# Five-layer heterogeneous graph transformer with relation-typed attention over gathered edges

A Trainium2 kernel in raw Bass, and a series of changes to it. Each change is traced through the code, then its result is given.

Each of `L` = 5 layers runs three phases, `project_`, `edges_` and `output_`, and `end_phase` makes all five engines meet between them. In `project_`, 49 node tiles pass through a double-buffered chain: GpSimd fills `staged`, PE transposes it into banks 0 and 1, the vector engine masks it by node type into `hmT`, PE forms K, V and Q in banks 2 and 3, and the scalar engine copies them to `kvT` and `qn`. `products` then multiplies K and V of each head by the relation matrices into banks 4 to 7, and the results go through `tab` to the DRAM `table`, with K scaled by `priw`. In `edges_`, GpSimd gathers table rows into a ring of 16 slots, and one-hot matmuls expand Q and sum the weighted messages per node tile; `output_` applies `wa` and updates `h`. Counting semaphores, whose awaited values mostly grow with layer and with tile or edge step, order the handovers.

## The inputs

The reference program's inputs, by name, type and shape:

~~~text
x: float32 [6250, 128]
src: int32 [100000]
dst: int32 [100000]
edge_type_6: int32 [100000]
node_type_3: int32 [6250]
L0_gnn_Wk: float32 [5, 3, 128, 128]
L0_gnn_Wq: float32 [5, 3, 128, 128]
L0_gnn_Wv: float32 [5, 3, 128, 128]
L0_gnn_Wa: float32 [5, 3, 128, 128]
L0_gnn_rel_pri: float32 [5, 4, 6]
L0_gnn_rel_att: float32 [5, 4, 6, 32, 32]
L0_gnn_rel_msg: float32 [5, 4, 6, 32, 32]
L0_gnn_skip: float32 [5, 3]
~~~

## The kernel

This version passes the check below. Parts that the changes do not touch are left out, as marked.

~~~python
from contextlib import ExitStack
import concourse.bass as bass
from concourse import mybir
F32 = mybir.dt.float32
BF16 = mybir.dt.bfloat16
I32 = mybir.dt.int32
ALU = mybir.AluOpType
ACT = mybir.ActivationFunctionType
AX = mybir.AxisListType.X
P = 128
N, E, D, H, HD = 6250, 100000, 128, 4, 32
NT, ET, L = 3, 6, 5
TILES = -(-N // P)
LAST = N - (TILES - 1) * P
CHUNKS = -(-E // P)
CB = -(-CHUNKS // P)
STEPS = CHUNKS + TILES - 1
QUADS = -(-STEPS // 4)
SP_ = 4 * QUADS
BS, BQ = 32, 8
BLOCKS = QUADS // BQ
assert BLOCKS * BQ == QUADS and BS * H == P and BS == 4 * BQ
RING = 2 * BQ
LAG = BQ + 4
ITERS = (QUADS - 2 * RING) // RING
assert QUADS == 2 * RING + ITERS * RING
TU = 8
TITERS = (TILES - 1 - 2 * TU) // TU
assert TILES == 2 * TU + TITERS * TU + 1
ROW = 2 * D
AW = D + H
BIG = 1.5e38
NO_DST = 30000.0
EPS = 1e-5
R4 = D // 32
def gnn(nc, x, src, dst, etype, ntype, Wk, Wq, Wv, Wa, pri, att, msg, skip, out):
    table = nc.dram_tensor("table", (TILES * P * ET, ROW), F32, kind="Internal").ap()
    table_tiles = table.rearrange("(t p e) c -> t p (e c)", p=P, e=ET)
    with ExitStack() as ctx:
        def sb(name, shape, dt=F32):
            return ctx.enter_context(nc.sbuf_tensor(name, shape, dt))
        def sem(name):
            return ctx.enter_context(nc.semaphore(name))
        ps = ctx.enter_context(nc.psum_tensor("ps", [P, 8, 512], F32))
# ... lines 45 to 103 left out
        def carve(*shape):
            n = 1
            for v in shape:
                n *= v
            v = flat[:, off[0]:off[0] + n]
            off[0] += n
            assert off[0] <= RING * 4 * ROW
            return v
        tab = carve(2, ET * ROW).rearrange("p (b e c) -> p b e c", b=2, e=ET)
        hmT = carve(2, NT * D).rearrange("p (b t c) -> p b t c", b=2, t=NT)
        kvT = carve(2, 2 * D).rearrange("p (b t c) -> p b t c", b=2, t=2)
        staged = carve(2, D).rearrange("p (b c) -> p b c", b=2)
        aggT = carve(2, D).rearrange("p (b c) -> p b c", b=2)
        rden = carve(TILES, H).rearrange("p (t c) -> p t c", c=H)
        share = carve(TILES, NT).rearrange("p (t c) -> p t c", c=NT)
        type_row = carve(TILES, P)
        s_load = sem("graph_loaded")
        s_x = sem("x_loaded")
        s_pool0 = sem("constants_ready")
        s_pre = sem("prepare_dve")
        s_prepe = sem("prepare_pe")
        s_w = sem("weights_loaded")
        s_wa = sem("wa_loaded")
        s_phase = sem("phase_ends")
        s_held = sem("waits_held")
        s_types = sem("types_loaded")
        s_hm = sem("staged_ready")
        s_tr = sem("transposed")
        s_hmT = sem("masked_transposed")
        s_kvq = sem("kvq_done")
        s_kvT = sem("kv_copied")
        s_qn = sem("q_copied")
        s_tabp = sem("table_products")
        s_tab01 = sem("table_heads_01")
        s_tab23 = sem("table_heads_23")
        s_tabk23 = sem("table_heads_23_scaled")
        s_tabst = [sem(f"table_stored{i}") for i in range(2)]
        s_hn = sem("denominators_ready")
        s_g = sem("wa_product")
        s_h = sem("h_updated")
        s_gath = [sem(f"gathered{i}") for i in range(RING)]
        s_idx = sem("indices_ready")
        s_oh = [sem(f"onehot_ready{i}") for i in range(2)]
        s_ohp = sem("onehot_transposed")
        s_ohT = sem("onehot_copied")
        s_qe = sem("q_expanded")
        s_dot = sem("dots_done")
        s_wm = sem("weighted_ready")
        s_ohf = sem("onehot32_ready")
        s_agg = sem("summed")
        s_add = sem("accumulated")
# ... lines 155 to 159 left out
        def positions(eng, body):
            for k in range(RING):
                body(k, k, 0, k // BQ)
            with eng.Fori(0, ITERS) as it:
                for k in range(RING):
                    body(it * RING + (RING + k), k, it + 1, it * 2 + (2 + k // BQ))
            for q in range(QUADS - RING, QUADS + LAG + 1):
                body(q, q % RING, q // RING, q // BQ)
        def tiles(eng, body):
            for k in range(TU):
                body(k, k % 2, k // 2)
            with eng.Fori(0, TITERS) as it:
                for k in range(TU):
                    body(it * TU + (TU + k), k % 2, it * (TU // 2) + (TU + k) // 2)
            for k in range(TILES - TU - 1, TILES):
                body(k, k % 2, k // 2)
        def stores_before(l, b, pair):
            return (l * (TILES - TILES // 2 if b == 0 else TILES // 2) + pair) * 16
        def at(i, n=1):
            return bass.ds(i, n)
        def tiles_of(q, engine):
            _, ts = nc.values_load_multi_w_load_instructions(
                tile_of[0:1, at(4 * q, 4)], engines=[engine], min_val=0, max_val=TILES - 1,
                skip_runtime_bounds_check_because="a step's tile counts the tiles 1..TILES-1 that began before it")
            return ts
        def is_first(v, n=1):
            return isinstance(v, int) and v < n
        def beyond(v, total=QUADS):
            return isinstance(v, int) and v >= total
        def summed(q):
            a = q - LAG
            return None if is_first(a, 0) or beyond(a) else a
        def piece(slot, n):
            k = slot % BQ
            return (None, None) if k > 3 or is_first(n) or beyond(n - 1, BLOCKS) else (k, n - 1)
        def is_last(v, total):
            return isinstance(v, int) and v == total - 1
        def hold(eng, semaphore, value):
            eng.wait_ge(semaphore, value)
            eng.sem_inc(s_held, 1)
        def end_phase(eng, number):
            eng.drain().then_inc(s_phase, 1)
            hold(eng, s_phase, 5 * number)
        PER = 3
        def number(l, k):
            return 2 + l * PER + k
        def layers(eng, edges_, output_, project_, last=None):
            end_phase(eng, 1)
            project_(0, 0)
            end_phase(eng, 2)
            def one(l):
                edges_(l)
                end_phase(eng, number(l, 1))
                output_(l)
                end_phase(eng, number(l, 2))
            with eng.Fori(0, L - 1) as l:
                one(l)
                project_(l + 1, 1)
                end_phase(eng, number(l, 3))
            one(L - 1)
            if last:
                last()
        def tr_base(l, out_):
            return l * (2 * TILES) + (TILES if out_ else 0)
        SM = 4
# ... lines 225 to 231 left out
        def prep_arrays():
            return ((dst_f.rearrange("p (k c) -> p k c", k=CB), 0),
                    (idx_f.rearrange("p (k c) -> p k c", k=CB), 1))
        def prep_sel(kb):
            return flat[:, 1024 + kb * SP_:1024 + (kb + 1) * SP_]
        def prep_dst():
            return step_dst
        block = ctx.enter_context(nc.Block())
        @block.sync
        def _(sp):
# ... lines 242 to 256 left out
            sp.dma_start(nt_raw[:, 0:TILES - 1],
                         ntype[0:(TILES - 1) * P].rearrange("(t p) -> p t", p=P),
                         allow_slow_non_contiguous=True).then_inc(s_load, 16)
            sp.dma_start(nt_raw[0:LAST, TILES - 1:TILES],
                         ntype[(TILES - 1) * P:N].rearrange("(p t) -> p t", t=1)).then_inc(s_load, 16)
# ... lines 262 to 267 left out
            def weights(l):
                for w, d in ((wk, Wk), (wq, Wq), (wv, Wv)):
                    for r in range(R4):
                        sp.dma_start(w[32 * r:32 * r + 32, :, :],
                                     d[at(l), :, r:D:R4, :].rearrange("l t i o -> (l i) t o")).then_inc(s_w, 16)
                for hh in range(H):
                    a, b = HD * hh, HD * hh + HD
                    for w, d in ((attw, att), (msgw, msg)):
                        sp.dma_start(w[a:b, :, :],
                                     d[at(l), hh, :, :, :].rearrange("l t i o -> (l i) t o")).then_inc(s_w, 16)
                sp.dma_start(priw[:], pri[at(l), :, :].broadcast_to((P, H, ET))).then_inc(s_w, 16)
            WN = 16 * (3 * R4 + 2 * H + 1)
            def wa_load(l):
                for r in range(R4):
                    sp.dma_start(wa[32 * r:32 * r + 32, :, :],
                                 Wa[at(l), :, r:D:R4, :].rearrange("l t i o -> (l i) t o")).then_inc(s_wa, 16)
            def types_load():
                whole = (TILES - 1) * P
                sp.dma_start(type_row[:, 0:whole].bitcast(I32),
                             ntype[0:whole].rearrange("(o n) -> o n", o=1).broadcast_to((P, whole))
                             ).then_inc(s_types, 16)
                sp.dma_start(type_row[:, whole:N].bitcast(I32),
                             ntype[whole:N].rearrange("(o n) -> o n", o=1).broadcast_to((P, LAST))
                             ).then_inc(s_types, 16)
            def edges_(l):
                wa_load(l)
                hold(sp, s_wa, l * (16 * R4) + 16 * R4)
                if not isinstance(l, int):
                    weights(l + 1)
                    hold(sp, s_w, l * WN + 2 * WN)
            def output_(l):
                if not isinstance(l, int):
                    types_load()
            def project_(l, later):
                if not later:
                    types_load()
                def body(t, b, pair):
                    hold(sp, s_tab01, l * TILES + t + 1)
                    hold(sp, s_tabk23, l * TILES + t + 1)
                    sp.dma_start(table_tiles[at(t), :, :].rearrange("t p c -> (t p) c"),
                                 tab[:, b].rearrange("p e c -> p (e c)")).then_inc(s_tabst[b], 16)
                tiles(sp, body)
                for b in range(2):
                    n = TILES - TILES // 2 if b == 0 else TILES // 2
                    hold(sp, s_tabst[b], l * (n * 16) + n * 16)
            sp.wait_ge(s_pool0, 3)
            weights(0)
            sp.wait_ge(s_w, WN)
            def last():
                xin = flat[:, 0:TILES * D].rearrange("p (t c) -> p t c", t=TILES)
                sp.dma_start(xin[:, 0:TILES - 1, :],
                             x[0:(TILES - 1) * P, :].rearrange("(t p) c -> p t c", p=P)).then_inc(s_x, 16)
                sp.dma_start(xin[0:LAST, TILES - 1, :], x[(TILES - 1) * P:N, :]).then_inc(s_x, 16)
                sp.wait_ge(s_h, L * TILES + 1)
                sp.dma_start(out[0:(TILES - 1) * P, :].rearrange("(t p) c -> p t c", p=P),
                             h[:, 0:TILES - 1, :]).then_inc(s_out, 16)
                sp.dma_start(out[(TILES - 1) * P:N, :], h[0:LAST, TILES - 1, :]).then_inc(s_out, 16)
                sp.wait_ge(s_out, 32)
            layers(sp, edges_, output_, project_, last)
        @block.gpsimd
        def _(pool):
# ... lines 329 to 346 left out
            def edges_(l):
                def body(q, slot, use, n):
                    if beyond(q):
                        return
                    if not is_first(q, RING):
                        hold(pool, s_wm, l * QUADS + q - (RING - 1))
                    half = slot // BQ
                    if is_first(q):
                        pool.tensor_copy(idx_now[:], idx[:, 0:2 * BS].rearrange("p (a c) -> p a c", a=2))
                        pool.drain()
                    if slot % BQ == 0 and not is_first(q, RING):
                        hold(pool, s_idx, l * (BLOCKS - 2) + n - 1)
                    for j in range(4):
                        c = 4 * (slot % BQ) + j
                        pool.indirect_dma_start(
                            out=rows[:, slot, j, :], out_offset=None, in_=table,
                            in_offset=bass.IndirectOffsetOnAxis(ap=idx_now[:, half, c:c + 1], axis=0)
                        ).then_inc(s_gath[slot], 16)
                positions(pool, body)
            def output_(l):
                hold(pool, s_hn, l + 1)
                def body(t, b, pair):
                    if not is_first(t, 2):
                        hold(pool, s_tr, tr_base(l, 1) + t - 1)
                    pool.tensor_tensor(staged[:, b, :].rearrange("p (r h c) -> p h c r", r=R4, h=H),
                                       acc[:, at(t), 0:D].rearrange("p a (h c r) -> p (a h) c r", h=H, r=R4),
                                       rden[:, at(t), :].rearrange("p a (h c r) -> p (a h) c r", c=1, r=1
                                                                   ).broadcast_to((P, H, HD // R4, R4)), ALU.mult)
                    pool.drain().then_inc(s_hm, 1)
                tiles(pool, body)
            def project_(l, later):
                def scaled(t, b):
                    hold(pool, s_tab23, l * TILES + t + 1)
                    k23 = tab[:, b, :, 2 * HD:4 * HD].rearrange("p e (h c) -> p h e c", h=2)
                    pool.tensor_tensor(k23, k23,
                                       priw[:, 2:4, :].rearrange("p h (e c) -> p h e c", c=1
                                                                 ).broadcast_to((P, 2, ET, HD)), ALU.mult)
                    pool.drain().then_inc(s_tabk23, 1)
                def body(t, b, pair):
                    if not is_first(t, 2):
                        hold(pool, s_tr, tr_base(l, 0) + t - 1)
                    pool.tensor_copy(staged[:, b, :].rearrange("p (r i) -> p r i", r=R4),
                                     h[:, at(t), :].rearrange("p a (i r) -> p r (a i)", r=R4))
                    pool.drain().then_inc(s_hm, 1)
                    if not is_first(t, 2):
                        scaled(t - 2, b)
                    if is_last(t, TILES):
                        scaled(t - 1, 1 - b)
                        scaled(t, b)
                tiles(pool, body)
            layers(pool, edges_, output_, project_)
        @block.tensor
        def _(pe):
            cnt = prod[:, 0, 0:TILES]
            pe.wait_ge(s_pre, 1)
            pe.matmul(ps[0:TILES - 1, 0, 0:1], cnt[:, 1:TILES], ones[:, 0:1], start=True,
                      stop=True).then_inc(s_prepe, 1)
            pe.wait_ge(s_pre, 2)
            below = wmsg[:].rearrange("p a b c -> p (a b c)")[0:TILES - 1, 0:SP_]
            for k in range(2):
                last = pe.matmul(ps[:, k, 0:SP_ // 2], ones[0:TILES - 1, :],
                                 below[:, k * (SP_ // 2):(k + 1) * (SP_ // 2)], start=True, stop=True)
            last.then_inc(s_prepe, 1)
            pe.wait_ge(s_pre, 3)
            for a, (arr, _) in enumerate(prep_arrays()):
                for k in range(2):
                    for kb in range(CB):
# ... lines 414 to 419 left out
            for e in range(2):
                for k in range(2):
                    last = pe.matmul(ps[0:4, 2 * e + k, 0:SP_ // 2], pick[:, e, :],
                                     dsts[:, k * (SP_ // 2):(k + 1) * (SP_ // 2)], start=True, stop=True)
            last.then_inc(s_prepe, 1)
            for a, v in enumerate((acc_, qn)):
                pe.wait_ge(s_pre, 5 + a)
                v = v[:].rearrange("p t c -> p (t c)")
                for n in range(BLOCKS):
                    pe.transpose(psf[:, n * P:(n + 1) * P], v[:, n * P:(n + 1) * P], ident[:])
                if a == 0:
                    pe.matmul(ps[:, 7, 0:BLOCKS], prod[:, 1, P:2 * P], dloc[:, 0:BLOCKS * BS:BS], start=True, stop=True)
                pe.drain().then_inc(s_prepe, 1)
            def project_(l, later):
                def go(t, b):
                    if not is_first(t, 2):
                        pe.wait_ge(s_hmT, tr_base(l, 0) + t - 1)
                    pe.wait_ge(s_hm, tr_base(l, 0) + t + 1)
                    pe.transpose(ps[:, b, 0:P], staged[:, b, :], ident[:]).then_inc(s_tr, 1)
                def products(t, b):
                    o = 1 - b
                    pe.wait_ge(s_kvT, l * TILES + t)
                    if not is_first(t, 2):
                        pe.wait_ge(s_tab01, l * TILES + t - 1)
                        pe.wait_ge(s_tab23, l * TILES + t - 1)
                    for a, w in enumerate((attw, msgw)):
                        for hh in range(H):
                            last = pe.matmul(ps[:, 4 + hh, a * ET * HD:(a + 1) * ET * HD],
                                             kvT[HD * hh:HD * hh + HD, o, a, :],
                                             w[HD * hh:HD * hh + HD, :, :].rearrange("p e c -> p (e c)"),
                                             start=True, stop=True)
                    last.then_inc(s_tabp, 1)
                def body(t, b, pair):
                    if is_first(t):
                        go(0, 0)
                    if not is_last(t, TILES):
                        go(t + 1, 1 - b)
                    pe.wait_ge(s_hmT, tr_base(l, 0) + t + 1)
                    if not is_first(t, 2):
                        pe.wait_ge(s_kvT, l * TILES + t - 1)
                        pe.wait_ge(s_qn, l * TILES + t - 1)
                    for a, w in enumerate((wk, wv)):
                        for t3 in range(NT):
                            pe.matmul(ps[:, 2 + b, a * P:(a + 1) * P], w[:, t3, :], hmT[:, b, t3, :],
                                      start=(t3 == 0), stop=(t3 == NT - 1))
                    for t3 in range(NT):
                        last = pe.matmul(ps[:, 2 + b, 2 * P:3 * P], hmT[:, b, t3, :], wq[:, t3, :],
                                         start=(t3 == 0), stop=(t3 == NT - 1))
                    last.then_inc(s_kvq, 1)
                    if not is_first(t):
                        products(t, b)
                    if is_last(t, TILES):
                        products(t + 1, 1 - b)
                tiles(pe, body)
            def output_(l):
                def go(t, b):
                    if not is_first(t, 2):
                        pe.wait_ge(s_hmT, tr_base(l, 1) + t - 1)
                    pe.wait_ge(s_hm, tr_base(l, 1) + t + 1)
                    pe.transpose(ps[:, b, 0:P], staged[:, b, :], ident[:]).then_inc(s_tr, 1)
                def body(t, b, pair):
                    if is_first(t):
                        go(0, 0)
                    if not is_last(t, TILES):
                        go(t + 1, 1 - b)
                    pe.wait_ge(s_hmT, tr_base(l, 1) + t + 1)
                    if not is_first(t, 2):
                        pe.wait_ge(s_h, l * TILES + t - 1)
                    pe.matmul(ps[:, 2 + b, 0:NT * D], aggT[:, b, :], wa[:].rearrange("p t c -> p (t c)"),
                              start=True, stop=True).then_inc(s_g, 1)
                tiles(pe, body)
            def edges_(l):
                def turn_onehot(q, b, pair):
                    pe.wait_ge(s_oh[b], l * (QUADS // 2) + pair + 1)
                    if not is_first(q):
                        pe.wait_ge(s_ohT, l * QUADS + q)
                    pb = ps[:, 0, :].bitcast(BF16)
                    for j in range(4):
                        last = pe.transpose(pb[:, j * P:(j + 1) * P], oh[:, b, j, :], identb[:])
                    last.then_inc(s_ohp, 1)
                def softmax_piece(k, n, par):
# ... lines 501 to 506 left out
                    if k == 1:
                        hold(pe, s_smd, g + 1)
                        pe.matmul(ps[0:H, 1, 0:2 * BS], same_head[:], ends[:].rearrange("p e s -> p (e s)"),
                                  start=True, stop=True).then_inc(s_smp, 1)
                    if k == 2:
                        hold(pe, s_smd, g + 2)
                        pe.matmul(ps[:, 1, 2 * BS:4 * BS], same_headT[:], carry[:].rearrange("p e s -> p (e s)"),
                                  start=True, stop=True).then_inc(s_smp, 1)
                    if k == 3:
                        hold(pe, s_sme, l * BLOCKS + n + 1)
                        pe.transpose(ps[:, 1, P:2 * P], aT[:], ident[:])
                        pe.matmul(ps[:, 1, 2 * P:2 * P + H], ones[0:H, :], fade4[:, 1, :],
                                  start=True, stop=True).then_inc(s_smp, 1)
                def body(q, slot, use, n):
                    b = slot % 2
                    if is_first(q):
                        turn_onehot(0, 0, 0)
                    if not beyond(q + 1):
                        turn_onehot(q + 1, 1 - b, use * (RING // 2) + (slot + 1) // 2)
                    if not beyond(q):
                        ts = tiles_of(q, mybir.EngineType.PE)
                        pe.wait_ge(s_ohT, l * QUADS + q + 1)
                        if not is_first(q, 2):
                            pe.wait_ge(s_dot, l * QUADS + q - 1)
                        for j in range(4):
                            last = pe.matmul(ps[:, 2 + b, j * P:(j + 1) * P], ohT[:, b, j, :],
                                             qn[:, at(ts[j]), :].rearrange("p a c -> p (a c)"),
                                             start=True, stop=True)
                        last.then_inc(s_qe, 1)
                    a = summed(q)
                    if a is not None:
                        ta = tiles_of(a, mybir.EngineType.PE)
                        pe.wait_ge(s_ohf, l * QUADS + a + 1)
                        pe.wait_ge(s_wm, l * QUADS + a + 1)
                        if not is_first(a, 2):
                            pe.wait_ge(s_add, l * QUADS + a - 1)
                        for i in range(2):
                            bank = ps[:, 4 + 2 * b + i, :]
                            pe.matmul(bank[:, AW:2 * AW], identb[:], zeros[:], start=True, stop=True)
                            pe.matmul(bank[:, 0:AW], ohf[:, b, 2 * i, :], wmsg[:, b, 2 * i, :],
                                      start=False, stop=True, skip_group_check=True)
                            on = nc.s_assert_within(
                                ta[2 * i + 1] - ta[2 * i], 0, 1,
                                skip_runtime_bounds_check_because="a step moves on by one tile at most")
                            last = pe.matmul(bank[:, at(on * AW, AW)],
                                             ohf[:, b, 2 * i + 1, :], wmsg[:, b, 2 * i + 1, :],
                                             start=False, stop=True, skip_group_check=True)
                        last.then_inc(s_agg, 1)
                    k, m = piece(slot, n)
                    if k is not None:
                        softmax_piece(k, m, 1 - slot // BQ)
                positions(pe, body)
            layers(pe, edges_, output_, project_)
        @block.scalar
        def _(act):
            def project_(l, later):
                def v_half(t, b, pair):
                    act.wait_ge(s_tabp, l * TILES + t + 1)
                    if not is_first(t, 2):
                        act.wait_ge(s_tabst[b], stores_before(l, b, pair))
                    for a in range(2):
                        last = act.copy(tab[:, b, :, a * D + 2 * HD:a * D + 4 * HD].rearrange("p e (h c) -> p h e c", h=2),
                                        ps[:, 6:8, a * ET * HD:(a + 1) * ET * HD].rearrange("p h (e c) -> p h e c", e=ET))
                    last.then_inc(s_tab23, 1)
                def body(t, b, pair):
                    act.wait_ge(s_kvq, l * TILES + t + 1)
                    if not is_first(t, 2):
                        act.wait_ge(s_tabp, l * TILES + t - 1)
                    act.copy(kvT[:, b].rearrange("p a c -> p (a c)"), ps[:, 2 + b, 0:2 * P]).then_inc(s_kvT, 1)
                    act.copy(qn[:, at(t), :].rearrange("p a c -> p (a c)"),
                             ps[:, 2 + b, 2 * P:3 * P]).then_inc(s_qn, 1)
                    if not is_first(t):
                        v_half(t - 1, 1 - b, pair - 1 + b)
                    if is_last(t, TILES):
                        v_half(t, b, pair)
                tiles(act, body)
            def output_(l):
                def body(t, b, pair):
                    act.wait_ge(s_tr, tr_base(l, 1) + t + 1)
                    if not is_first(t, 2):
                        act.wait_ge(s_g, l * TILES + t - 1)
                    act.copy(aggT[:, b, :], ps[:, b, 0:P]).then_inc(s_hmT, 1)
                tiles(act, body)
            def edges_(l):
                squares = prod[:, 1, :].bitcast(BF16).rearrange("p (u c) -> p u c", u=2)
                def onehot(out_, q, b, turn, used=None):
                    if isinstance(q, int):
                        act.drain()
                    for j in range(4):
                        act.activation(squares[:, turn % 2, j * P:(j + 1) * P], iota_n[:], ACT.Square,
                                       bias=dloc[:, at(4 * q + j)], scale=-1.0)
                    act.drain()
                    if used is not None:
                        act.wait_ge(s_agg, used)
                    return act.activation(out_[:, b].rearrange("p s c -> p (s c)"), squares[:, turn % 2, :],
                                          ACT.Relu, bias=ones[:, 0:1], scale=-1.0)
                def body(q, slot, use, n):
                    b = slot % 2
                    turn = 3 * (slot // 2)
                    if is_first(q):
                        onehot(oh, 0, 0, 1).then_inc(s_oh[0], 1)
                    if not beyond(q):
                        act.wait_ge(s_ohp, l * QUADS + q + 1)
                        if not is_first(q, 2):
                            act.wait_ge(s_qe, l * QUADS + q - 1)
                        act.copy(ohT[:, b].rearrange("p s c -> p (s c)"),
                                 ps[:, 0, :].bitcast(BF16)[:, 0:4 * P]).then_inc(s_ohT, 1)
                    k, m = piece(slot, n)
                    if k == 3:
                        act.wait_ge(s_smd, l * (SM * BLOCKS) + SM * m + 3)
                        act.activation(fade4[:, 1, :], fade4[:, 0, :], ACT.Exp)
                        act.activation(aT[:], aT[:], ACT.Exp).then_inc(s_sme, 1)
                    if b == 0 and not beyond(q + 2):
                        onehot(oh, q + 2, b, turn).then_inc(s_oh[b], 1)
                    a = summed(q + 1)
                    if a is not None:
                        onehot(ohf, a, 1 - b, turn + 1 + b, None if is_first(a, 2) else l * QUADS + a - 1).then_inc(s_ohf, 1)
                positions(act, body)
            act.wait_ge(s_load, 16 * 12)
            act.activation(beta[:, :, 0:NT], alpha[:, :, 0:NT], ACT.Exp, scale=-1.0).then_inc(s_act, 1)
            def last():
                act.wait_ge(s_smd, L * SM * BLOCKS + 1)
                act.activation(prod[:, 0, 0:TILES], prod[:, 1, 0:TILES], ACT.Sqrt).then_inc(s_act, 1)
            layers(act, edges_, output_, project_, last)
        @block.vector
        def _(dve):
# ... lines 633 to 668 left out
            def two(v):
                return v.rearrange("p (k c) -> p k c", k=2)
# ... lines 671 to 683 left out
            def repeated(v):
                return v[:, 0:4 * QUADS].rearrange("p (s h) -> p s h", h=1).broadcast_to((P, 4 * QUADS, H))
# ... lines 686 to 692 left out
            def to_cap(o, v):
                return dve.tensor_scalar(o, v, 2 * BIG, -BIG, ALU.mult, ALU.add)
# ... lines 695 to 710 left out
            def by_block(v):
                return v[:, 0:4 * QUADS].rearrange("p (n s) -> p n s", s=BS)
            dve.tensor_tensor(join_fwd[:, :, 1:BS + 1], by_block(one), by_block(join), ALU.min)
            dve.tensor_tensor(join_bwd[:], one, join[:, 1:SP_ + 1], ALU.min)
            NB = BLOCKS * P
# ... lines 716 to 741 left out
            for t3 in range(NT):
                dve.tensor_scalar(tmask[:, :, t3], nt_raw, float(t3), None, ALU.is_equal)
            gate = prod[:, 1, 16:16 + L * NT].rearrange("p (l t) -> p l t", l=L)
            dve.wait_ge(s_act, 1)
            dve.tensor_scalar(gate, beta[:, :, 0:NT], 1.0, None, ALU.add)
            dve.drain()
            dve.reciprocal(gate, gate)
            dve.drain()
            for l in range(L):
                dve.tensor_scalar(alpha[:, l, :], tmask[:, :, 0], gate[:, l, 0:1], None, ALU.mult)
            for t3 in range(1, NT):
                dve.drain()
                for l in range(L):
                    dve.scalar_tensor_tensor(out=alpha[:, l, :], in0=tmask[:, :, t3], scalar=gate[:, l, t3:t3 + 1],
                                             in1=alpha[:, l, :], op0=ALU.mult, op1=ALU.add)
            dve.drain()
            dve.tensor_scalar(beta[:], alpha[:], -1.0, 1.0, ALU.mult, ALU.add)
            def project_(l, later):
                dve.tensor_scalar(priw[:], priw[:], float(HD) ** -0.5, None, ALU.mult)
                dve.memset(type_row[:, N:TILES * P].bitcast(I32), 0)
                dve.drain()
                hold(dve, s_types, l * 32 + 32)
                def masked(t, b):
                    dve.wait_ge(s_tr, tr_base(l, 0) + t + 1)
                    if not is_first(t, 2):
                        dve.wait_ge(s_kvq, l * TILES + t - 1)
                    types = type_row[:, at(t * P, P)].bitcast(I32)
                    for t3 in range(NT):
                        last = dve.scalar_tensor_tensor(out=hmT[:, b, t3, :], in0=types, scalar=float(t3),
                                                        in1=ps[:, b, 0:P], op0=ALU.is_equal, op1=ALU.mult)
                    last.then_inc(s_hmT, 1)
                def k_half(t, b, pair):
                    dve.wait_ge(s_tabp, l * TILES + t + 1)
                    if not is_first(t, 2):
                        dve.wait_ge(s_tabst[b], stores_before(l, b, pair))
                    dve.tensor_tensor(
                        tab[:, b, :, 0:2 * HD].rearrange("p e (h c) -> p h e c", h=2),
                        ps[:, 4:6, 0:ET * HD].rearrange("p h (e c) -> p h e c", e=ET),
                        priw[:, 0:2, :].rearrange("p h (e c) -> p h e c", c=1
                                                  ).broadcast_to((P, 2, ET, HD)), ALU.mult)
                    dve.tensor_copy(tab[:, b, :, D:D + 2 * HD].rearrange("p e (h c) -> p h e c", h=2),
                                    ps[:, 4:6, ET * HD:2 * ET * HD].rearrange("p h (e c) -> p h e c", e=ET)
                                    ).then_inc(s_tab01, 1)
                def body(t, b, pair):
                    if is_first(t):
                        masked(0, 0)
                    if not is_last(t, TILES):
                        masked(t + 1, 1 - b)
                    if not is_first(t):
                        k_half(t - 1, 1 - b, pair - 1 + b)
                    if is_last(t, TILES):
                        k_half(t, b, pair)
                tiles(dve, body)
            def output_(l):
                dve.tensor_scalar(rden, acc[:, :, D:AW], 0.5, None, ALU.max)
                dve.tensor_tensor(share, tmask[:], alpha[:, at(l), :].rearrange("p a (t c) -> p (a t) c", c=1
                                                                                ).broadcast_to((P, TILES, NT)),
                                  ALU.mult)
                dve.drain()
                dve.reciprocal(rden, rden)
                dve.drain().then_inc(s_hn, 1)
                dve.tensor_tensor(h[:], h[:], beta[:, at(l), :].rearrange("p a (t c) -> p (a t) c", c=1
                                                                          ).broadcast_to((P, TILES, D)), ALU.mult)
                dve.drain()
                def body(t, b, pair):
                    hrow = h[:, at(t), :].rearrange("p a c -> p (a c)")
                    dve.wait_ge(s_g, l * TILES + t + 1)
                    for t3 in range(NT):
                        last = dve.scalar_tensor_tensor(out=hrow, in0=ps[:, 2 + b, t3 * D:(t3 + 1) * D],
                                                        scalar=share[:, at(t), t3:t3 + 1].rearrange("p a b -> p (a b)"),
                                                        in1=hrow, op0=ALU.mult, op1=ALU.add)
                        if t3 < NT - 1:
                            dve.drain()
                    last.then_inc(s_h, 1)
                tiles(dve, body)
            def edges_(l):
                def onehot(q, b):
                    for j in range(4):
                        last = dve.tensor_scalar(oh[:, b, j, :], iota_nb[:], dloc[:, at(4 * q + j)], None,
                                                 ALU.is_equal)
                    return last
                def softmax_piece(k, n, par):
                    g = l * (SM * BLOCKS) + SM * n
                    def maxima():
                        dve.tensor_tensor_scan(mT[:], seg_now[:, 0:P], mT[:], -BIG, ALU.min, ALU.max)
                        dve.drain()
                        dve.tensor_tensor_scan(mT[:, ::-1], seg_now[:, 1:P + 1][:, ::-1], mT[:, ::-1], -BIG,
                                               ALU.min, ALU.max)
                        dve.drain()
# ... lines 831 to 903 left out
                    def add_window(i):
                        if c is not None:
                            window = acc_[:, at(ts[2 * i], 2), :].rearrange("p a c -> p (a c)")
                            dve.tensor_tensor(window, window, ps[:, 4 + 2 * (1 - b) + i, 0:2 * AW], ALU.add)
# ... lines 908 to 965 left out
_INS = ['x', 'src', 'dst', 'edge_type_6', 'node_type_3', 'L0_gnn_Wk', 'L0_gnn_Wq', 'L0_gnn_Wv', 'L0_gnn_Wa',
        'L0_gnn_rel_pri', 'L0_gnn_rel_att', 'L0_gnn_rel_msg', 'L0_gnn_skip']
def kernel(**inputs):
# ... lines 969 to 974 left out
    for name in _INS:
        a = _np.ascontiguousarray(inputs[name])
        arrays[f"in_{name}"] = a
        args.append(nc.dram_tensor(f"in_{name}", a.shape, _mybir.dt.from_np(a.dtype), kind="ExternalInput").ap())
    args.append(nc.dram_tensor("out_0", (N, D), _mybir.dt.float32, kind="ExternalOutput").ap())
# ... lines 980 to 983 left out
~~~

## The check

Each version is built for the chip and then run in the instruction-level simulator with its race detector on. The run must end, and the outputs must be finite and agree with the reference within bounds. A version can fail by a data race (a PSUM bank conflict among them), a semaphore race, a deadlock, NaN or inf, wrong values, a read of memory that it has not written, or a refusal by the build. The simulator fills memory that was never written with NaN and refuses most reads of bytes that still belong to an earlier tile.

## Change 1, to the kernel above

~~~diff
--- before.py
+++ after.py
@@ -770,27 +770,23 @@
                         last = dve.scalar_tensor_tensor(out=hmT[:, b, t3, :], in0=types, scalar=float(t3),
                                                         in1=ps[:, b, 0:P], op0=ALU.is_equal, op1=ALU.mult)
                     last.then_inc(s_hmT, 1)
-                def k_half(t, b, pair):
+                def heads_01(t, b, pair):
                     dve.wait_ge(s_tabp, l * TILES + t + 1)
                     if not is_first(t, 2):
                         dve.wait_ge(s_tabst[b], stores_before(l, b, pair))
-                    dve.tensor_tensor(
-                        tab[:, b, :, 0:2 * HD].rearrange("p e (h c) -> p h e c", h=2),
-                        ps[:, 4:6, 0:ET * HD].rearrange("p h (e c) -> p h e c", e=ET),
-                        priw[:, 0:2, :].rearrange("p h (e c) -> p h e c", c=1
-                                                  ).broadcast_to((P, 2, ET, HD)), ALU.mult)
-                    dve.tensor_copy(tab[:, b, :, D:D + 2 * HD].rearrange("p e (h c) -> p h e c", h=2),
-                                    ps[:, 4:6, ET * HD:2 * ET * HD].rearrange("p h (e c) -> p h e c", e=ET)
-                                    ).then_inc(s_tab01, 1)
+                    for a in range(2):
+                        last = dve.tensor_copy(tab[:, b, :, a * D:a * D + 2 * HD].rearrange("p e (h c) -> p h e c", h=2),
+                                               ps[:, 4:6, a * ET * HD:(a + 1) * ET * HD].rearrange("p h (e c) -> p h e c", e=ET))
+                    last.then_inc(s_tab01, 1)
                 def body(t, b, pair):
                     if is_first(t):
                         masked(0, 0)
                     if not is_last(t, TILES):
                         masked(t + 1, 1 - b)
                     if not is_first(t):
-                        k_half(t - 1, 1 - b, pair - 1 + b)
+                        heads_01(t - 1, 1 - b, pair - 1 + b)
                     if is_last(t, TILES):
-                        k_half(t, b, pair)
+                        heads_01(t, b, pair)
                 tiles(dve, body)
             def output_(l):
                 dve.tensor_scalar(rden, acc[:, :, D:AW], 0.5, None, ALU.max)
~~~

On the vector engine, `k_half` becomes `heads_01`, which fills the K and V columns of heads 0 and 1 in `tab` with two `tensor_copy` calls, in place of a multiplication by `priw` and one copy. Two things are to be checked: whether the K columns of heads 0 and 1 are multiplied by `priw` before the store to `table`, and whether `s_tab01` rises once per tile, only after both halves are written.

With `HD` = 32, the copy for `a` = 0 moves columns 0 to 191 of banks 4 and 5 into `tab` columns 0 to 63, the K of heads 0 and 1. The one multiplication of `tab` by `priw` left in the five printed `project_` functions is GpSimd's `scaled`, whose `k23` spans `2 * HD:4 * HD`, columns 64 to 127, against `priw[:, 2:4, :]`. The store then sends all of `tab[:, b]` to `table`. K of heads 0 and 1 arrives there without the relation prior and without `float(HD) ** -0.5`, about 0.177.

`last` is the copy for `a` = 1, and the vector queue is in order, so `s_tab01` rises after both copies. `heads_01` is called 49 times a layer, which matches `l * TILES + t + 1`. The synchronization holds.

The edge phase is unchanged and takes gathered K as scaled already: during it, in every layer but the last, `weights(l + 1)` reloads `priw` with the next layer's prior. Two of four heads therefore enter the softmax with wrong logits in every layer, and the output is wrong.

Verdict: it gives wrong values.

Result: the version gave wrong values.

~~~text
output 0 (6250, 128): relative error 1.414e+00 (under 2e-2 is asked for); farthest at (3312, 60): -4.4412384033203125 for 2.387110948562622
~~~

## Change 2, to the kernel above

~~~diff
--- before.py
+++ after.py
@@ -134,9 +134,10 @@
         s_kvT = sem("kv_copied")
         s_qn = sem("q_copied")
         s_tabp = sem("table_products")
-        s_tab01 = sem("table_heads_01")
-        s_tab23 = sem("table_heads_23")
-        s_tabk23 = sem("table_heads_23_scaled")
+        s_tabk1 = sem("table_k_heads_01")
+        s_tabv1 = sem("table_v_heads_23")
+        s_tabk = sem("table_k_half")
+        s_tabv = sem("table_v_half")
         s_tabst = [sem(f"table_stored{i}") for i in range(2)]
         s_hn = sem("denominators_ready")
         s_g = sem("wa_product")
@@ -302,8 +303,8 @@
                 if not later:
                     types_load()
                 def body(t, b, pair):
-                    hold(sp, s_tab01, l * TILES + t + 1)
-                    hold(sp, s_tabk23, l * TILES + t + 1)
+                    hold(sp, s_tabk, l * TILES + t + 1)
+                    hold(sp, s_tabv, l * TILES + t + 1)
                     sp.dma_start(table_tiles[at(t), :, :].rearrange("t p c -> (t p) c"),
                                  tab[:, b].rearrange("p e c -> p (e c)")).then_inc(s_tabst[b], 16)
                 tiles(sp, body)
@@ -375,24 +376,12 @@
                     pool.drain().then_inc(s_hm, 1)
                 tiles(pool, body)
             def project_(l, later):
-                def scaled(t, b):
-                    hold(pool, s_tab23, l * TILES + t + 1)
-                    k23 = tab[:, b, :, 2 * HD:4 * HD].rearrange("p e (h c) -> p h e c", h=2)
-                    pool.tensor_tensor(k23, k23,
-                                       priw[:, 2:4, :].rearrange("p h (e c) -> p h e c", c=1
-                                                                 ).broadcast_to((P, 2, ET, HD)), ALU.mult)
-                    pool.drain().then_inc(s_tabk23, 1)
                 def body(t, b, pair):
                     if not is_first(t, 2):
                         hold(pool, s_tr, tr_base(l, 0) + t - 1)
                     pool.tensor_copy(staged[:, b, :].rearrange("p (r i) -> p r i", r=R4),
                                      h[:, at(t), :].rearrange("p a (i r) -> p r (a i)", r=R4))
                     pool.drain().then_inc(s_hm, 1)
-                    if not is_first(t, 2):
-                        scaled(t - 2, b)
-                    if is_last(t, TILES):
-                        scaled(t - 1, 1 - b)
-                        scaled(t, b)
                 tiles(pool, body)
             layers(pool, edges_, output_, project_)
         @block.tensor
@@ -440,14 +429,15 @@
                     o = 1 - b
                     pe.wait_ge(s_kvT, l * TILES + t)
                     if not is_first(t, 2):
-                        pe.wait_ge(s_tab01, l * TILES + t - 1)
-                        pe.wait_ge(s_tab23, l * TILES + t - 1)
-                    for a, w in enumerate((attw, msgw)):
-                        for hh in range(H):
-                            last = pe.matmul(ps[:, 4 + hh, a * ET * HD:(a + 1) * ET * HD],
-                                             kvT[HD * hh:HD * hh + HD, o, a, :],
-                                             w[HD * hh:HD * hh + HD, :, :].rearrange("p e c -> p (e c)"),
-                                             start=True, stop=True)
+                        pe.wait_ge(s_tabk, l * TILES + t - 1)
+                        pe.wait_ge(s_tabv, l * TILES + t - 1)
+                    for hh, a, bank, side in ((0, 0, 4, 0), (1, 0, 5, 0), (2, 1, 6, 1), (3, 1, 7, 1),
+                                              (2, 0, 4, 1), (3, 0, 5, 1), (0, 1, 6, 0), (1, 1, 7, 0)):
+                        w = (attw, msgw)[a]
+                        last = pe.matmul(ps[:, bank, side * ET * HD:(side + 1) * ET * HD],
+                                         kvT[HD * hh:HD * hh + HD, o, a, :],
+                                         w[HD * hh:HD * hh + HD, :, :].rearrange("p e c -> p (e c)"),
+                                         start=True, stop=True)
                     last.then_inc(s_tabp, 1)
                 def body(t, b, pair):
                     if is_first(t):
@@ -564,10 +554,12 @@
                     act.wait_ge(s_tabp, l * TILES + t + 1)
                     if not is_first(t, 2):
                         act.wait_ge(s_tabst[b], stores_before(l, b, pair))
-                    for a in range(2):
-                        last = act.copy(tab[:, b, :, a * D + 2 * HD:a * D + 4 * HD].rearrange("p e (h c) -> p h e c", h=2),
-                                        ps[:, 6:8, a * ET * HD:(a + 1) * ET * HD].rearrange("p h (e c) -> p h e c", e=ET))
-                    last.then_inc(s_tab23, 1)
+                    def heads(a):
+                        return act.copy(tab[:, b, :, D + a * HD:D + (a + 2) * HD].rearrange("p e (h c) -> p h e c", h=2),
+                                        ps[:, 4 + a:6 + a, ET * HD:2 * ET * HD].rearrange("p h (e c) -> p h e c", e=ET))
+                    heads(2).then_inc(s_tabv1, 1)
+                    act.wait_ge(s_tabk1, l * TILES + t + 1)
+                    heads(0).then_inc(s_tabv, 1)
                 def body(t, b, pair):
                     act.wait_ge(s_kvq, l * TILES + t + 1)
                     if not is_first(t, 2):
@@ -774,14 +766,15 @@
                     dve.wait_ge(s_tabp, l * TILES + t + 1)
                     if not is_first(t, 2):
                         dve.wait_ge(s_tabst[b], stores_before(l, b, pair))
-                    dve.tensor_tensor(
-                        tab[:, b, :, 0:2 * HD].rearrange("p e (h c) -> p h e c", h=2),
-                        ps[:, 4:6, 0:ET * HD].rearrange("p h (e c) -> p h e c", e=ET),
-                        priw[:, 0:2, :].rearrange("p h (e c) -> p h e c", c=1
-                                                  ).broadcast_to((P, 2, ET, HD)), ALU.mult)
-                    dve.tensor_copy(tab[:, b, :, D:D + 2 * HD].rearrange("p e (h c) -> p h e c", h=2),
-                                    ps[:, 4:6, ET * HD:2 * ET * HD].rearrange("p h (e c) -> p h e c", e=ET)
-                                    ).then_inc(s_tab01, 1)
+                    def heads(a):
+                        return dve.tensor_tensor(
+                            tab[:, b, :, a * HD:(a + 2) * HD].rearrange("p e (h c) -> p h e c", h=2),
+                            ps[:, 4 + a:6 + a, 0:ET * HD].rearrange("p h (e c) -> p h e c", e=ET),
+                            priw[:, a:a + 2, :].rearrange("p h (e c) -> p h e c", c=1
+                                                          ).broadcast_to((P, 2, ET, HD)), ALU.mult)
+                    heads(0).then_inc(s_tabk1, 1)
+                    dve.wait_ge(s_tabv1, l * TILES + t + 1)
+                    heads(2).then_inc(s_tabk, 1)
                 def body(t, b, pair):
                     if is_first(t):
                         masked(0, 0)
~~~

The change drops the GpSimd `scaled` step, has the vector engine scale all K heads and the scalar engine copy all V heads in two turns, and reorders the matmuls and their banks in `products`. Two things are to be checked: whether `heads` on each engine reads the bank and columns where `products` puts that head's K or V, and whether `s_tabk1` and `s_tabv1` keep the engines in different banks.

By the tuples, columns 0 to 191 of banks 4 to 7 hold K0, K1, V0, V1, and columns 192 to 383 hold K2, K3, V2, V3. The vector engine's `heads(2)` reads columns 0 to 191 of banks 6 and 7, so it puts V0 and V1 into the K columns of heads 2 and 3. The scalar engine's `heads(0)` puts K2 and K3 into V columns. These values are wrong, but only the final comparison sees that.

The vector engine enters banks 6 and 7 after `s_tabv1`, the scalar engine enters 4 and 5 after `s_tabk1`, and each increment sits on the read that leaves the pair. The turns hold.

`kvT[HD * hh:HD * hh + HD, o, a, :]` starts at partition 32 × `hh`, which is the row tile. The first matmul writes bank 4 from row tile 0, the fifth writes bank 4 from partition 64, and no wait stands between them. The Trainium skill, "PSUM — Partial Sum Buffer", says different row tiles may not access one bank together and that software must order them. This race lies in the first `products`, before any row is stored, so it is met first.

Verdict: it fails with a data race.

Result: the version failed with a data race.

~~~text
PsumBankConflict: PSUM bank conflict (core 0): PE WRITE(ps) and the earlier PE WRITE(ps) both use PSUM bank 4, partitions 0-31, and nothing orders them: the earlier instruction is PE instruction #110 and engine PE is only synchronized with PE instructions through #99. PSUM collision: two Tensor Engine matmuls from different row tiles (stationary operands at SBUF partitions 0 and 64, tiling mode 32x128) write the same PSUM bank quadrant (partitions 0-127 and 0-127) without ordering. The PE array runs different row tiles of one tiling mode concurrently; on trn2 this is NRT error 1004 (PSUM_COLLISION) at 4 or more fp32 columns per matmul and silently wrong sums at 1-2 columns. Order the two with a semaphore wait, or put them on different banks. (neuron-cc's scheduler fences such pairs, in a pass concourse does not run; Tile serializes the accesses to each PSUM bank.)
[cut]
~~~

## Change 3, to the kernel above

~~~diff
--- before.py
+++ after.py
@@ -134,9 +134,10 @@
         s_kvT = sem("kv_copied")
         s_qn = sem("q_copied")
         s_tabp = sem("table_products")
-        s_tab01 = sem("table_heads_01")
-        s_tab23 = sem("table_heads_23")
-        s_tabk23 = sem("table_heads_23_scaled")
+        s_tabk1 = sem("table_k_heads_01")
+        s_tabv1 = sem("table_v_heads_23")
+        s_tabk = sem("table_k_half")
+        s_tabv = sem("table_v_half")
         s_tabst = [sem(f"table_stored{i}") for i in range(2)]
         s_hn = sem("denominators_ready")
         s_g = sem("wa_product")
@@ -291,7 +292,7 @@
                              ).then_inc(s_types, 16)
             def edges_(l):
                 wa_load(l)
-                hold(sp, s_wa, l * (16 * R4) + 16 * R4)
+                hold(sp, s_wa, l * 16 + 16)
                 if not isinstance(l, int):
                     weights(l + 1)
                     hold(sp, s_w, l * WN + 2 * WN)
@@ -302,8 +303,8 @@
                 if not later:
                     types_load()
                 def body(t, b, pair):
-                    hold(sp, s_tab01, l * TILES + t + 1)
-                    hold(sp, s_tabk23, l * TILES + t + 1)
+                    hold(sp, s_tabk, l * TILES + t + 1)
+                    hold(sp, s_tabv, l * TILES + t + 1)
                     sp.dma_start(table_tiles[at(t), :, :].rearrange("t p c -> (t p) c"),
                                  tab[:, b].rearrange("p e c -> p (e c)")).then_inc(s_tabst[b], 16)
                 tiles(sp, body)
@@ -375,24 +376,12 @@
                     pool.drain().then_inc(s_hm, 1)
                 tiles(pool, body)
             def project_(l, later):
-                def scaled(t, b):
-                    hold(pool, s_tab23, l * TILES + t + 1)
-                    k23 = tab[:, b, :, 2 * HD:4 * HD].rearrange("p e (h c) -> p h e c", h=2)
-                    pool.tensor_tensor(k23, k23,
-                                       priw[:, 2:4, :].rearrange("p h (e c) -> p h e c", c=1
-                                                                 ).broadcast_to((P, 2, ET, HD)), ALU.mult)
-                    pool.drain().then_inc(s_tabk23, 1)
                 def body(t, b, pair):
                     if not is_first(t, 2):
                         hold(pool, s_tr, tr_base(l, 0) + t - 1)
                     pool.tensor_copy(staged[:, b, :].rearrange("p (r i) -> p r i", r=R4),
                                      h[:, at(t), :].rearrange("p a (i r) -> p r (a i)", r=R4))
                     pool.drain().then_inc(s_hm, 1)
-                    if not is_first(t, 2):
-                        scaled(t - 2, b)
-                    if is_last(t, TILES):
-                        scaled(t - 1, 1 - b)
-                        scaled(t, b)
                 tiles(pool, body)
             layers(pool, edges_, output_, project_)
         @block.tensor
@@ -440,8 +429,8 @@
                     o = 1 - b
                     pe.wait_ge(s_kvT, l * TILES + t)
                     if not is_first(t, 2):
-                        pe.wait_ge(s_tab01, l * TILES + t - 1)
-                        pe.wait_ge(s_tab23, l * TILES + t - 1)
+                        pe.wait_ge(s_tabk, l * TILES + t - 1)
+                        pe.wait_ge(s_tabv, l * TILES + t - 1)
                     for a, w in enumerate((attw, msgw)):
                         for hh in range(H):
                             last = pe.matmul(ps[:, 4 + hh, a * ET * HD:(a + 1) * ET * HD],
@@ -564,10 +553,12 @@
                     act.wait_ge(s_tabp, l * TILES + t + 1)
                     if not is_first(t, 2):
                         act.wait_ge(s_tabst[b], stores_before(l, b, pair))
-                    for a in range(2):
-                        last = act.copy(tab[:, b, :, a * D + 2 * HD:a * D + 4 * HD].rearrange("p e (h c) -> p h e c", h=2),
-                                        ps[:, 6:8, a * ET * HD:(a + 1) * ET * HD].rearrange("p h (e c) -> p h e c", e=ET))
-                    last.then_inc(s_tab23, 1)
+                    def heads(a):
+                        return act.copy(tab[:, b, :, D + a * HD:D + (a + 2) * HD].rearrange("p e (h c) -> p h e c", h=2),
+                                        ps[:, 4 + a:6 + a, ET * HD:2 * ET * HD].rearrange("p h (e c) -> p h e c", e=ET))
+                    heads(2).then_inc(s_tabv1, 1)
+                    act.wait_ge(s_tabk1, l * TILES + t + 1)
+                    heads(0).then_inc(s_tabv, 1)
                 def body(t, b, pair):
                     act.wait_ge(s_kvq, l * TILES + t + 1)
                     if not is_first(t, 2):
@@ -774,14 +765,15 @@
                     dve.wait_ge(s_tabp, l * TILES + t + 1)
                     if not is_first(t, 2):
                         dve.wait_ge(s_tabst[b], stores_before(l, b, pair))
-                    dve.tensor_tensor(
-                        tab[:, b, :, 0:2 * HD].rearrange("p e (h c) -> p h e c", h=2),
-                        ps[:, 4:6, 0:ET * HD].rearrange("p h (e c) -> p h e c", e=ET),
-                        priw[:, 0:2, :].rearrange("p h (e c) -> p h e c", c=1
-                                                  ).broadcast_to((P, 2, ET, HD)), ALU.mult)
-                    dve.tensor_copy(tab[:, b, :, D:D + 2 * HD].rearrange("p e (h c) -> p h e c", h=2),
-                                    ps[:, 4:6, ET * HD:2 * ET * HD].rearrange("p h (e c) -> p h e c", e=ET)
-                                    ).then_inc(s_tab01, 1)
+                    def heads(a):
+                        return dve.tensor_tensor(
+                            tab[:, b, :, a * HD:(a + 2) * HD].rearrange("p e (h c) -> p h e c", h=2),
+                            ps[:, 4 + a:6 + a, 0:ET * HD].rearrange("p h (e c) -> p h e c", e=ET),
+                            priw[:, a:a + 2, :].rearrange("p h (e c) -> p h e c", c=1
+                                                          ).broadcast_to((P, 2, ET, HD)), ALU.mult)
+                    heads(0).then_inc(s_tabk1, 1)
+                    dve.wait_ge(s_tabv1, l * TILES + t + 1)
+                    heads(2).then_inc(s_tabk, 1)
                 def body(t, b, pair):
                     if is_first(t):
                         masked(0, 0)
~~~

The change drops the GpSimd `scaled` step, splits the table evacuation into K on the vector engine and V on the scalar engine with bank turns, and changes the `s_wa` value awaited in `edges_`. Two things are to be checked: whether `s_tabk1` and `s_tabv1` keep the two engines out of the same bank of `ps`, and whether the `s_wa` wait covers all `R4` loads of `wa` for that layer.

The vector engine's `heads(0)` reads banks 4 and 5 and raises `s_tabk1`; it enters 6 and 7 only after `dve.wait_ge(s_tabv1, l * TILES + t + 1)`. The scalar engine reads 6 and 7 first, raises `s_tabv1`, and enters 4 and 5 after `s_tabk1`. Each pair is left before the other engine enters it, and each increment precedes its own engine's wait, so this place holds.

`R4` is 128 // 32 = 4, so `wa_load` issues four DMAs of 32 partitions, each with `.then_inc(s_wa, 16)`: 64 per layer. At `l` = 0 the wait asks for 16 with all four in flight. At `l` = 1 it asks for 32, below the 64 that layer 0's loads alone add.

The Trainium skill, "DMA: Bandwidth & Descriptors", says each DMA's 16 comes in separate increments, and that a partial count, below the total of the DMAs in flight that share it, does not tell which bytes landed. The value 16 can thus be met after one load or by parts of several. PE's `output_` reads `wa[:]` without its own wait on `s_wa`, so it relies on SP's wait, and the first such wait is already a race.

Verdict: it fails with a semaphore race.

Result: the version failed with a semaphore race.

~~~text
SemaphoreRace: SP (I-319) waits for semaphore $106 wa_loaded >= 16, which can be met by SP (I-298) (incremented it to 16) and also by SP (I-313) (incremented it to 64): on hardware the wait may pass after either.
~~~

## Change 4, to the kernel above

~~~diff
--- before.py
+++ after.py
@@ -134,9 +134,10 @@
         s_kvT = sem("kv_copied")
         s_qn = sem("q_copied")
         s_tabp = sem("table_products")
-        s_tab01 = sem("table_heads_01")
-        s_tab23 = sem("table_heads_23")
-        s_tabk23 = sem("table_heads_23_scaled")
+        s_tabk1 = sem("table_k_heads_01")
+        s_tabv1 = sem("table_v_heads_23")
+        s_tabk = sem("table_k_half")
+        s_tabv = sem("table_v_half")
         s_tabst = [sem(f"table_stored{i}") for i in range(2)]
         s_hn = sem("denominators_ready")
         s_g = sem("wa_product")
@@ -302,8 +303,8 @@
                 if not later:
                     types_load()
                 def body(t, b, pair):
-                    hold(sp, s_tab01, l * TILES + t + 1)
-                    hold(sp, s_tabk23, l * TILES + t + 1)
+                    hold(sp, s_tabk, l * TILES + t + 1)
+                    hold(sp, s_tabv, l * TILES + t + 1)
                     sp.dma_start(table_tiles[at(t), :, :].rearrange("t p c -> (t p) c"),
                                  tab[:, b].rearrange("p e c -> p (e c)")).then_inc(s_tabst[b], 16)
                 tiles(sp, body)
@@ -375,24 +376,12 @@
                     pool.drain().then_inc(s_hm, 1)
                 tiles(pool, body)
             def project_(l, later):
-                def scaled(t, b):
-                    hold(pool, s_tab23, l * TILES + t + 1)
-                    k23 = tab[:, b, :, 2 * HD:4 * HD].rearrange("p e (h c) -> p h e c", h=2)
-                    pool.tensor_tensor(k23, k23,
-                                       priw[:, 2:4, :].rearrange("p h (e c) -> p h e c", c=1
-                                                                 ).broadcast_to((P, 2, ET, HD)), ALU.mult)
-                    pool.drain().then_inc(s_tabk23, 1)
                 def body(t, b, pair):
                     if not is_first(t, 2):
                         hold(pool, s_tr, tr_base(l, 0) + t - 1)
                     pool.tensor_copy(staged[:, b, :].rearrange("p (r i) -> p r i", r=R4),
                                      h[:, at(t), :].rearrange("p a (i r) -> p r (a i)", r=R4))
                     pool.drain().then_inc(s_hm, 1)
-                    if not is_first(t, 2):
-                        scaled(t - 2, b)
-                    if is_last(t, TILES):
-                        scaled(t - 1, 1 - b)
-                        scaled(t, b)
                 tiles(pool, body)
             layers(pool, edges_, output_, project_)
         @block.tensor
@@ -440,8 +429,8 @@
                     o = 1 - b
                     pe.wait_ge(s_kvT, l * TILES + t)
                     if not is_first(t, 2):
-                        pe.wait_ge(s_tab01, l * TILES + t - 1)
-                        pe.wait_ge(s_tab23, l * TILES + t - 1)
+                        pe.wait_ge(s_tabk, l * TILES + t - 1)
+                        pe.wait_ge(s_tabv, l * TILES + t - 1)
                     for a, w in enumerate((attw, msgw)):
                         for hh in range(H):
                             last = pe.matmul(ps[:, 4 + hh, a * ET * HD:(a + 1) * ET * HD],
@@ -564,10 +553,12 @@
                     act.wait_ge(s_tabp, l * TILES + t + 1)
                     if not is_first(t, 2):
                         act.wait_ge(s_tabst[b], stores_before(l, b, pair))
-                    for a in range(2):
-                        last = act.copy(tab[:, b, :, a * D + 2 * HD:a * D + 4 * HD].rearrange("p e (h c) -> p h e c", h=2),
-                                        ps[:, 6:8, a * ET * HD:(a + 1) * ET * HD].rearrange("p h (e c) -> p h e c", e=ET))
-                    last.then_inc(s_tab23, 1)
+                    def heads(a):
+                        return act.copy(tab[:, b, :, D + a * HD:D + (a + 2) * HD].rearrange("p e (h c) -> p h e c", h=2),
+                                        ps[:, 4 + a:6 + a, ET * HD:2 * ET * HD].rearrange("p h (e c) -> p h e c", e=ET))
+                    heads(2).then_inc(s_tabv1, 1)
+                    act.wait_ge(s_tabk1, l * TILES + t + 1)
+                    heads(0).then_inc(s_tabv, 1)
                 def body(t, b, pair):
                     act.wait_ge(s_kvq, l * TILES + t + 1)
                     if not is_first(t, 2):
@@ -774,14 +765,15 @@
                     dve.wait_ge(s_tabp, l * TILES + t + 1)
                     if not is_first(t, 2):
                         dve.wait_ge(s_tabst[b], stores_before(l, b, pair))
-                    dve.tensor_tensor(
-                        tab[:, b, :, 0:2 * HD].rearrange("p e (h c) -> p h e c", h=2),
-                        ps[:, 4:6, 0:ET * HD].rearrange("p h (e c) -> p h e c", e=ET),
-                        priw[:, 0:2, :].rearrange("p h (e c) -> p h e c", c=1
-                                                  ).broadcast_to((P, 2, ET, HD)), ALU.mult)
-                    dve.tensor_copy(tab[:, b, :, D:D + 2 * HD].rearrange("p e (h c) -> p h e c", h=2),
-                                    ps[:, 4:6, ET * HD:2 * ET * HD].rearrange("p h (e c) -> p h e c", e=ET)
-                                    ).then_inc(s_tab01, 1)
+                    def heads(a):
+                        return dve.tensor_tensor(
+                            tab[:, b, :, a * HD:(a + 2) * HD].rearrange("p e (h c) -> p h e c", h=2),
+                            ps[:, 4 + a:6 + a, 0:ET * HD].rearrange("p h (e c) -> p h e c", e=ET),
+                            priw[:, a:a + 2, :].rearrange("p h (e c) -> p h e c", c=1
+                                                          ).broadcast_to((P, 2, ET, HD)), ALU.mult)
+                    heads(0).then_inc(s_tabk1, 1)
+                    dve.wait_ge(s_tabv1, l * TILES + t + 1)
+                    heads(2).then_inc(s_tabk, 1)
                 def body(t, b, pair):
                     if is_first(t):
                         masked(0, 0)
~~~

The change drops the GpSimd `scaled` step and has the vector engine scale all K heads and the scalar engine copy all V heads, the two swapping bank pairs halfway. Two things are to be checked: whether the crossed waits on `s_tabk1` and `s_tabv1` can always be met and keep the engines in different banks, and whether `s_tabk` and `s_tabv` cover every read of banks 4 to 7 before `products` rewrites them.

On the vector engine `heads(0)` reads banks 4 and 5 and raises `s_tabk1`; then come the wait for `s_tabv1` and `heads(2)` on banks 6 and 7. The scalar engine reads 6 and 7, raises `s_tabv1`, waits for `s_tabk1`, and reads 4 and 5. Each increment precedes its engine's crossed wait. The scalar engine reaches `v_half` of tile `t - 1` after tile `t`'s `s_kvq`, which needs `masked` of tile `t`, issued one vector body earlier. The scalar engine's waits on `s_tabp` and `s_tabst` in `v_half` ask for the same values as those in `k_half`. No circle forms, and within a tile each engine enters its second pair only after the other engine's read of it completed.

`s_tabk` rises on the vector `heads(2)`, which followed `s_tabv1`; `s_tabv` rises on the scalar `heads(0)`, which followed `s_tabk1`. Together they prove all four reads. From `t` = 2 on, `products` at `t` writes tile `t - 1` after both reach `l * TILES + t - 1`, the count through tile `t - 2`, with 49 increments per layer; at `t` = 1 `end_phase` orders it after the phase before. A new first half needs the next `s_tabp`, so it cannot meet an old second half. SP holds on both before the store, when all 256 columns are written and K is scaled by `priw` for all four heads.

Verdict: it passes the check.

Result: the version passed the check.
